# A change to a kernel

A Trainium2 kernel in Tile. Each change is traced through the code before it is run; then its result is given, and at the end why.

## The inputs

From the reference program:

~~~python
kernel_name = 'mk_pixart_seq_d1_seqx_r4_5fe24f'
~~~

The reference program's inputs, by name, type and shape:

~~~text
x: float32 [16, 256, 256]
cond_1024: float32 [16, 256]
ctx_1024: float32 [16, 256, 256]
L0_xcond_W_mod: float32 [256, 1536]
L0_xcond_b_mod: float32 [1536]
L0_xcond_W_qkv: float32 [256, 768]
L0_xcond_b_qkv: float32 [768]
L0_xcond_W_proj: float32 [256, 256]
L0_xcond_b_proj: float32 [256]
L0_xcond_W_qc: float32 [256, 256]
L0_xcond_b_qc: float32 [256]
L0_xcond_W_kvc: float32 [256, 512]
L0_xcond_b_kvc: float32 [512]
L0_xcond_W_cproj: float32 [256, 256]
L0_xcond_b_cproj: float32 [256]
L0_xcond_W_mlp1: float32 [256, 1024]
L0_xcond_b_mlp1: float32 [1024]
L0_xcond_W_mlp2: float32 [1024, 256]
L0_xcond_b_mlp2: float32 [256]
~~~

## The kernel

This version passes the check below. Parts that the changes do not touch are left out, as marked.

~~~python
from collections import defaultdict
from itertools import islice, zip_longest
from contextlib import ExitStack
import concourse.bass as bass
import concourse.tile as tile
from concourse import mybir
from concourse.masks import make_identity
from concourse._compat import with_exitstack
F32 = mybir.dt.float32
F32R = mybir.dt.float32r
AF = mybir.ActivationFunctionType
ALU = mybir.AluOpType
AX = mybir.AxisListType
P = 128
EPS = 1e-6
@with_exitstack
def pixart_block(
    ctx: ExitStack,
    tc: tile.TileContext,
    x, cond, ctxt,
    W_mod, b_mod, W_qkv, W_proj, b_proj, W_qc, W_kvc,
    W_cproj, b_cproj, W_mlp1, W_mlp2, b_mlp2, bias_rows,
    out,
):
    nc = tc.nc
    B, N, H = x.shape
    NH = 16
    HD = H // NH
    SCALE = HD ** -0.5
    NT = N // P
    KC = H // P
    MLP = W_mlp1.shape[1]
    NF = MLP // P
    class InOrder:
        def __init__(self, eng, on):
            self.eng, self.on = eng, on
        def __getattr__(self, op):
            f = getattr(self.eng, op)
            def issue(*a, **k):
                i = f(*a, **k)
                return tc.keep_in_program_order(i) if self.on else i
            return issue
    E_ = {'M': ((-46, -37, -26, -24, -20, -20, -18), (-26, -17, -10, -8, 1, 1, 1), (-3, 1, 4, 7, 9, 9, 9), (8, 11, 13, 15)), 'LN': {'s': 'pool', 'c': 'pool', 'q': 'pool'}, 'ON': (1, 1, 1), 'H': (7, 11, 14, 15), 'AP': 23, 'DV': (1, 2), 'E': (-14, -6, -2, 2), 'HP': (1, 0, 2), 'W1P': [(-9, 3), (-8, 3), (-7, 3), (-6, 3), (-4, 5), (-4, 7), (-3, 1), (-3, 5)], 'W2P': [(-4, 3), (-4, 7), (-3, 2), (-3, 4), (-3, 6), (-3, 7), (-2, 0), (-2, 2), (-2, 4), (-2, 6), (-1, 0)], 'PRE': 'z0qp z0kp load ld2 ld3 rest L0a L0b silu b9 brow turn b2 L0f scale hik lok T0t shift b1 T0h T0l hiq one0a loq hiv bk K0a K0m L1a L1n lov L2a L2b bq K0h K0x K0y L1e K0l K0s Q0a Q0m Q0h Q0x0 Q0y0a T1t Q0l Q0s0 Q0r ldm T1h V0a V0b z1qa T1l bv L2c z1kp L3a L3b L3p L3c K1a K1b', 'SL': {(-1, 0): 'Q1a Q1b K1x K1y K1l K1s', (-1, 1): 'T2t T2h T2p V1a Q1x Q1y Q1l Q1s', (-1, 2): 'V1b rest', (-1, 3): 'rest z2ka', (-1, 4): 'M0 rest one1 ld4', (-1, 5): 'K2a vone', (-1, 6): 'K2m z2qa', (-1, 7): 'cpm2 c1 one2', (0, 0): 'cpm0 rest', (0, 1): 'rest', (0, 4): 'rest', (1, 0): 'rest', (1, 2): 'rest', (1, 4): 'rest'}}
    PE = InOrder(nc.tensor, True)
    ACT, DVE, POOL, SP = (InOrder(e, True) for e in (nc.scalar, nc.vector, nc.gpsimd, nc.sync))
    const = ctx.enter_context(tc.tile_pool(name="const", bufs=1))
    work = ctx.enter_context(tc.tile_pool(name="work", bufs=2))
    dram = ctx.enter_context(tc.tile_pool(name="dram", bufs=2, space=bass.MemoryType.DRAM))
    psum = ctx.enter_context(tc.tile_pool(name="psum", bufs=2, space=bass.MemoryType.PSUM))
    LONG, SHORT = "gen", "tr"
    def ps_gen(name, tag=SHORT):
        return psum.tile([P, 512], F32, tag=tag, name=name, bufs=1 if tag == LONG else 3)
    zw = work.tile([P, 2, 256], F32, tag="R", name="zw", bufs=1)[:, 0]
    DVE.memset(zw, 0.0)
    wz = const.tile([P, P], F32, name="wz")
    DVE.memset(wz, 0.0)
    ident = const.tile([P, P], F32, name="ident")
    make_identity(nc, ident)
    mhalf = const.tile([P, 2], F32, name="mhalf")
    POOL.memset(mhalf, -0.5)
    def gap(pool, n, name):
        pool.tile([P, n // 4], F32, tag=name, name=name, bufs=1)
    APART = 16
    big, qks = [], []
    for i in range(3):
        if i == 2:
            gap(const, 64, "gap_w2")
        t = const.tile([P, 16 * N + APART], F32R, name=f"big{i}")
        big.append(t[:, :16 * N].rearrange("p (s a n) -> p s a n", s=2, n=N))
        qks.append([t[:, c:c + 8 * N].rearrange("p (a n) -> p a n", n=N) for c in (0, 8 * N + APART)])
    vts = [const.tile([P, NT, NH, 32], F32, name=f"v{i}") for i in range(3)]
    wt = const.tile([P, 16 * H + 2 * APART], F32R, name="wself")
    wself = wt[:, :16 * H].rearrange("p (a h) -> p a h", h=H)
    wtok = wt[:, 8 * H + 2 * APART:].rearrange("p (a h) -> p a h", h=H)
    cb = const.tile([P, H], F32, name="cb")
    ones = cb[:8]
    DVE.memset(ones, 1.0)
    sw = work.tile([P, 2, 256], F32, tag="y", name="sw", bufs=1)
# ... lines 79 to 82 left out
    ct_ = work.tile([B, 2, H], F32, tag="qkh", name="c_sb", bufs=3)
# ... lines 84 to 86 left out
    X = {}
    def tok(ap, b):
        return ap[b].rearrange("(t p) h -> p t h", p=P)
    def load_x(b):
        X[b] = work.tile([P, NT, H], F32, tag="x", name=f"x_{b}", bufs=6)
        SP.dma_start(X[b], tok(x, b))
    brow = const.tile([32, P], F32, name="brow")
    def stage(w_ap, c0, name, tag="pt", bufs=5, t=None, q=SP):
        if t is None:
            t = work.tile([P, KC, H], F32, tag=tag, name=name, bufs=bufs)
        q.dma_start(t, w_ap[:, c0:c0 + H].rearrange("(k p) c -> p k c", p=P))
        return t
    def apart(w):
        return w.rearrange("p k (q c) -> p k c q", c=KC)
    def chunks_of(w):
        return w.rearrange("p k (c q) -> p k c q", c=KC)
    def split(hi, lo, src, eng=POOL, hp=0):
        (DVE, POOL, ACT)[E_['HP'][hp]].tensor_copy(hi, src) if E_['HP'][hp] < 2 else ACT.copy(hi, src)
        eng.tensor_tensor(lo, src, hi, ALU.subtract)
    def stage_rows(t, w_ap):
        for i in range(4):
            r = i % 2 * P + i // 2 * 64
            SP.dma_start(t[32 * i:32 * i + 32], w_ap[r:r + 64].rearrange("(g q) c -> q g c", q=32))
    def wtile(name, c):
        return [const.tile([P, KC, c], F32R, name=f"{name}{s}") for s in ("h", "l")]
# ... lines 112 to 115 left out
    cpT = const.tile([P, 12, B], F32, name="cpT")
    bqkv = const.tile([P, 6, B], F32, name="bqkv")
    sc1 = const.tile([P, 2, 2, B], F32, name="sc1")
    bT = const.tile([P, 32], F32, name="bT")
    bP = const.tile([P, 2, 2, KC], F32, name="bP")
    sT = const.tile([P, KC, B], F32, name="sT")
    gd = dram.tile([B, 4, H], F32, name="gd", bufs=1)
    cd = dram.tile([1, H], F32, name="cd", bufs=1)
    st = psum.tile([P, 2, 512], F32, tag="st", name="st", bufs=1)
    sp = psum.tile([P, 2, 512], F32, tag="s", name="s", bufs=1)
    spots = []
    def cols(dst, src, rhs, bias, name, stack=False, more=0.0):
        pst = st[:, len(spots) % 2, 2 * B * len(spots):]
        spots.append(name)
        n = 0
        for w in src:
            for t in range(w.shape[2] // P):
                for k in range(KC):
                    PE.matmul(pst[:, n * B:n * B + P], w[:, k, t::2] if stack else w[:, k, t * P:(t + 1) * P], rhs[:, k],
                              start=(k == 0), stop=(k == KC - 1))
                n += 1
        DVE.scalar_tensor_tensor(dst, pst[:, :n * B].rearrange("p (n b) -> p n b", b=B), more,
                                 bias.unsqueeze(2).to_broadcast([P, n, B]), ALU.add, ALU.add)
    def busy(n, where):
        for _ in range(n):
            PE.matmul(where[:, :P], zw[:, :P], zw[:, :P], start=True, stop=True)
    ts = [work.tile([P, 2, KC, H], F32, tag="pt", name=f"wf{i}", bufs=5) for i in range(3)]
    wm0, wm1, wk, wq, wv = (ts[i // 2][:, i % 2] for i in range(5))
    dummy = const.tile([P, 2], F32, name="dummy")
    def f_load():
        X[0] = work.tile([P, NT, H], F32, tag="x", name="x_0", bufs=6)
        ACT.dma_start(X[0], tok(x, 0))
        for i, r in enumerate((BQKV, BQC)):
            ACT.dma_start(bP[:, i], bias_rows[r:r + 4].rearrange("(s r) (q c) -> (r q) s c", r=2, c=KC))
        stage(W_mod, H, "", t=wm1)
        SP.dma_start(brow, bias_rows)
        stage(W_qkv, H, "", t=wk)
        stage(W_mod, 0, "", t=wm0)
        stage(W_qkv, 0, "", t=wq)
        load_x(1)
        stage(W_qkv, 2 * H, "", t=wv)
    def f_silu():
        ACT.activation(dummy, mhalf, AF.Tanh)
        ACT.activation(th, c_sb, AF.Tanh, scale=0.5)
        DVE.scalar_tensor_tensor(th, th, 1.0, c_sb, ALU.add, ALU.mult)
    def f_turn():
        pst = st[:, 1, 480:]
        for k in range(KC):
            PE.transpose(pst[:, k * B:(k + 1) * B], th[:, k * P:(k + 1) * P], ident[:B, :B])
        for dst in (sw[:, :, :B], sT):
            ACT.mul(dst, pst[:, :KC * B].rearrange("p (k b) -> p k b", k=KC), 0.5)
    def f_brow():
        pst = sp[:, 1, :32]
        PE.transpose(pst[:, :32], brow, ident[:32, :32])
        ACT.copy(bT, pst[:, :32])
    def f_scale():
        cols(sc1[:, 0], [wm1], sw, bT[:, BMOD + 2:BMOD + 4], "scale", more=1.0)
    def f_shift():
        cols(shT[:, :, :B], [wm0], sw, bT[:, BMOD:BMOD + 2], "shift")
    def f_b(i):
        w = (wq, wk, wv)[i]
        cols(bqkv[:, 2 * i:2 * i + 2], [w], shT, bP[:, 0, i] if i < 2 else bT[:, BQKV + 4:BQKV + 6],
             "b" + "qkv"[i], i < 2)
    def f_hi(i):
        src, dst = (wq, wk, wv)[i], (Wq, Wk, Wv)[i][0]
        if i < 2:
            src, dst = apart(src), chunks_of(dst)
        ACT.copy(dst, src)
    def f_lo(i):
        w = (Wq, Wk, Wv)[i]
        if i < 2:
            POOL.tensor_tensor(chunks_of(w[1]), apart((wq, wk)[i]), chunks_of(w[0]), ALU.subtract)
        else:
            POOL.tensor_tensor(w[1], wv, w[0], ALU.subtract)
    def f_mod_load():
        for k, w in ((0, wm0), (2, wm1)):
            stage(W_mod, (3 + k // 2) * H, "", t=w)
    def f_mod(k):
        pst = ps_gen(f"cpm{k}", SHORT)
        for n in range(KC):
            for i in range(KC):
                PE.matmul(pst[:, n * B:(n + 1) * B], (wm0, wm1)[k // 2][:, i, n * P:(n + 1) * P], sT[:, i],
                          start=(i == 0), stop=(i == KC - 1))
        DVE.tensor_tensor(cpT[:, 6 + k:8 + k], pst[:, :KC * B].rearrange("p (n b) -> p n b", b=B),
                          bT[:, BMOD + 6 + k:BMOD + 8 + k].unsqueeze(2).to_broadcast([P, KC, B]), ALU.add)
        if k:
            DVE.tensor_scalar(sc1[:, 1], cpT[:, 8:10], 1.0, None, ALU.add)
    def setup_rest():
        gb = work.tile([B, 2, 2, H], F32, tag="pt", name="gb", bufs=5)
        gA, bb = gb[:, 0], gb[:, 1]
        cs = work.tile([1, 2, H], F32, tag="xg", name="cs")
# ... lines 207 to 213 left out
        pst = ps_gen("ps_ga")
# ... lines 215 to 219 left out
        pst = ps_gen("ps_pb")
# ... lines 221 to 228 left out
        pst = ps_gen("ps_cb")
# ... lines 230 to 251 left out
    def layernorm(src, name):
        o = Box()
        def stats():
            o.st = work.tile([P, NT, 6], F32, tag="bnst", bufs=4, name=f"st_{name}")
            for t in range(NT):
                DVE.bn_stats(o.st[:, t], src()[:, t])
        def rstd(power=True):
            o.mv = work.tile([P, NT, 2], F32, tag="bnmv", bufs=4, name=f"mv_{name}")
            for t in range(NT):
                DVE.bn_aggr(o.mv[:, t], o.st[:, t])
            o.rs = work.tile([P, NT], F32, tag="rstd", bufs=4, name=f"rs_{name}")
            if power:
                o.pow()
        def pow():
            POOL.tensor_scalar(o.rs, o.mv[:, :, 1], EPS, None, ALU.add)
            POOL.tensor_tensor(o.rs, o.rs, mhalf, ALU.pow)
        def apply(eng=E_['LN'].get(name[0])):
            o.xn = work.tile([P, NT, H], F32, tag="xn", name=f"xn_{name}", bufs=3)
            for t in range(NT):
                if eng == "act":
                    ACT.activation(o.xn[:, t], src()[:, t], AF.Identity, bias=o.nb[:, t:t + 1],
                                   scale=o.rs[:, t:t + 1])
                else:
                    (DVE if eng == "dve" else POOL).tensor_scalar(
                        o.xn[:, t], src()[:, t], o.mv[:, t, 0:1], o.rs[:, t:t + 1],
                        ALU.subtract, ALU.mult)
        def apply_half(t, eng=POOL):
            if t == 0:
                o.xn = work.tile([P, NT, H], F32, tag="xn", name=f"xn_{name}", bufs=3)
                eng.tensor_scalar(o.xn[:, t], src()[:, t], o.mv[:, t, 0:1], o.rs[:, t:t + 1],
                                   ALU.subtract, ALU.mult)
            else:
                ACT.activation(o.xn[:, t], src()[:, t], AF.Identity, bias=o.nb[:, t:t + 1],
                               scale=o.rs[:, t:t + 1])
        def rstd_bias():
            rstd(False)
            o.nb = work.tile([P, NT], F32, tag="rstd", name=f"nb_{name}", bufs=4)
            DVE.tensor_scalar(o.nb, o.mv[:, :, 0], -1.0, None, ALU.mult)
            pow()
            POOL.tensor_tensor(o.nb, o.nb, o.rs, ALU.mult)
        o.rstd_bias = rstd_bias
        def apply_bias():
            o.nb = work.tile([P, NT], F32, tag="rstd", name=f"nb_{name}", bufs=4)
            DVE.scalar_tensor_tensor(o.nb, o.mv[:, :, 0], -1.0, o.rs, ALU.mult, ALU.mult)
        o.apply_half, o.apply_bias = apply_half, apply_bias
        def stat(t):
            if t == 0:
                o.st = work.tile([P, NT, 6], F32, tag="bnst", bufs=4, name=f"st_{name}")
            DVE.bn_stats(o.st[:, t], src()[:, t])
        o.steps, o.pow, o.stat = [stats, rstd, apply], pow, stat
        return o
    def transposed(src, name, scale=None, pool=False):
        o = Box()
        def place():
            o.ps = ps_gen(f"psT_{name}", SHORT)
        def turn(fs=range(KC)):
            if len(fs) == KC:
                place()
            for f in fs:
                for t in range(NT):
                    PE.transpose(o.ps[:, f * N + t * P:f * N + (t + 1) * P],
                                 src()[:, t, f * P:(f + 1) * P], ident)
        def high():
            hi = work.tile([P, KC, N], F32R, tag="xTh", name=f"xTh_{name}", bufs=4)
            lo = work.tile([P, KC, N], F32R, tag="xTl", name=f"xTl_{name}", bufs=4)
            o.xT = (hi, lo)
            if scale is None:
                ACT.copy(hi.rearrange("p k n -> p (k n)"), o.ps)
            else:
                for f in range(KC):
                    ACT.activation(hi[:, f], o.ps[:, f * N:(f + 1) * N], AF.Identity, scale=scale[f])
        def low():
            hi, lo = o.xT
            if scale is None:
                DVE.tensor_tensor(lo.rearrange("p k n -> p (k n)"), o.ps,
                                  hi.rearrange("p k n -> p (k n)"), ALU.subtract)
            else:
                for f in range(KC):
                    DVE.scalar_tensor_tensor(lo[:, f], o.ps[:, f * N:(f + 1) * N], scale[f],
                                             hi[:, f], ALU.mult, ALU.subtract)
        def full():
            o.y = work.tile([P, KC, N], F32, tag="y", name=f"y_{name}", bufs=1)
            if scale is None:
                ACT.copy(o.y.rearrange("p k n -> p (k n)"), o.ps)
            else:
                for f in range(KC):
                    ACT.activation(o.y[:, f], o.ps[:, f * N:(f + 1) * N], AF.Identity, scale=scale[f])
        def rest_pool():
            hi, lo = o.xT
            POOL.tensor_tensor(lo, o.y, hi, ALU.subtract)
        def low_pool():
            full()
            rest_pool()
        o.full, o.rest_pool, o.place = full, rest_pool, place
        o.parts = [turn, high, low]
        o.low_pool = low_pool
        o.turn, o.high, o.low = turn, high, low_pool if pool else low
        return o
    def mm3(dst, W, f, xT):
        n = 0
        for k in range(KC):
            for a, b in ((W[0], xT[0]), (W[0], xT[1]), (W[1], xT[0])):
                PE.matmul(dst, a[:, k, f * P:(f + 1) * P], b[:, k],
                          start=(n == 0), stop=(n == 3 * KC - 1))
                n += 1
    def mm3_tok(dst, xT, t, W, kn=KC, start=True, stop=True):
        n = 0
        for k in range(kn):
            for a, b in ((xT[0], W[0]), (xT[0], W[1]), (xT[1], W[0])):
                PE.matmul(dst, a[:, k, t * P:(t + 1) * P], b[:, k],
                          start=(start and n == 0), stop=(stop and n == 3 * kn - 1))
                n += 1
    def lane(o, half):
        rows = slice(half * 64, half * 64 + 64)
        for low in (False, True):
            for f in range(2):
                for k in range(KC):
                    for a, b in (((1, 0),) if low else ((0, 0), (0, 1))):
                        xT, W = o.src.xT, o.W
                        x_, w_ = xT[a][rows, k], W[b][rows, k]
                        if o.tok:
                            x_ = x_[:, f * P:(f + 1) * P]
                        else:
                            w_ = w_[:, f * P:(f + 1) * P]
                        PE.matmul(o.ps[:, f * N:(f + 1) * N], *((x_, w_) if o.tok else (w_, x_)),
                                  start=o.fresh, stop=(half == 1 and low and k == KC - 1),
                                  skip_group_check=True)
                        o.fresh = False
                        yield
    def lanes(x, y):
        if x:
            x.ps, x.fresh = ps_gen(f"ps_{x.name}", LONG if x.tok else SHORT), True
        return zip_longest(*(lane(o, half) for half, o in enumerate((x, y)) if o))
    def run(steps, n=12):
        for _ in islice(steps, n):
            pass
    def to_stack(W, src, bias, dst, which, name):
        o = Box()
        lo_row = (2, 1)[which]
        o.W, o.src, o.tok, o.name = W, src, False, name
        def first():
            o.ps = ps_gen(f"ps_{name}", SHORT)
            mm3(o.ps[:, 0:N], W, 0, src.xT)
        def third():
            mm3(o.ps[:, N:], W, 1, src.xT)
        def second():
            third()
            high()
        def high():
            o.hi = work.tile([P, KC, N], F32R, tag="qkh", name=f"h_{name}", bufs=3)
            for f in range(KC):
                ACT.activation(o.hi[:, f], o.ps[:, f * N:(f + 1) * N], AF.Identity, bias=bias[f])
        def low():
            if name == "k0":
                gap(work, 64, "gap_l")
            o.lo = work.tile([P, KC, N], F32R, tag="qkl", name=f"l_{name}", bufs=3)
            if name == "k0":
                gap(work, 192, "gap_mx")
            for f in range(KC):
                DVE.scalar_tensor_tensor(o.lo[:, f], o.ps[:, f * N:(f + 1) * N], bias[f], o.hi[:, f],
                                         ALU.add, ALU.subtract)
        def low_pool():
            o.lo = work.tile([P, KC, N], F32R, tag="qkl", name=f"l_{name}", bufs=3)
            y = work.tile([P, KC, N], F32, tag="y", name=f"y_{name}", bufs=1)
            for f in range(KC):
                ACT.activation(y[:, f], o.ps[:, f * N:(f + 1) * N], AF.Identity, bias=bias[f])
            POOL.tensor_tensor(o.lo, y, o.hi, ALU.subtract)
        def send(part, q=SP):
            row = (0, 3 - lo_row, lo_row)[part]
            q.dma_start(dst[row:row + 4 * 31 + 1:4].bitcast(F32), (o.hi if part < 2 else o.lo).bitcast(F32))
        def send_some(part, gs, q=SP):
            row, src = (0, 3 - lo_row, lo_row)[part], o.hi if part < 2 else o.lo
            for g in gs:
                q.dma_start(dst[row:row + 4 * 31 + 1:4, 2 * g:2 * g + 2].bitcast(F32),
                            src[g:g + 4 * 31 + 1:4].bitcast(F32))
# ... lines 427 to 432 left out
        o.send_low = lambda: send(2)
        o.steps = [first, second]
        return o
    def to_v(W, src, vt, name):
        o = Box()
        o.W, o.src, o.tok, o.name = W, src, True, f"v_{name}"
        def first():
            o.ps = ps_gen(f"psv_{name}", LONG)
            mm3_tok(o.ps[:, 0:H], src.xT, 0, W)
        def second():
            mm3_tok(o.ps[:, H:], src.xT, 1, W)
            keep()
        def keep():
            ACT.copy(vt[:, :, :, 0:2 * HD:2], o.ps.rearrange("p (t h i) -> p t h i", t=NT, h=NH))
        o.steps = [first, second]
# ... lines 448 to 450 left out
    G = {}
    X2d = dram.tile([B, N, H], F32, name="x2d", bufs=1)
    def load(u):
        if u.kind == "s":
            load_x(u.b)
        else:
            u.ct = work.tile([P, NT, H], F32, tag="c", name=f"c_{u.b}")
            SP.dma_start(u.ct, tok(ctxt, u.b))
    def bc_t(ap):
        return ap.unsqueeze(1).to_broadcast([P, NT, H])
    def build_pre(u):
        b = u.b
        u.mx = None
        if u.kind == "s":
            ln = layernorm(lambda: X[b], f"s{b}")
            u.ln = [ln]
            T = transposed(lambda: ln.xn, f"s{b}", [sc1[:, 0, f, b:b + 1] for f in range(KC)])
# ... lines 468 to 481 left out
    def build_post(u):
        b, name = u.b, f"{u.kind}{u.b}"
        W = Wp if u.kind == "s" else Wcp
        o = Box()
        def begin():
            if u.kind == "c":
                return
            G[b] = work.tile([P, 2, H], F32, tag="g", name=f"g_{b}", bufs=3)
            SP.dma_start(G[b].rearrange("p a h -> p (a h)"),
                         gd[b, 0:2].rearrange("a h -> (a h)").partition_broadcast(P))
        def gate():
            if u.kind == "c":
                return
            o.xg = work.tile([P, NT, H], F32, tag="xg", name=f"xg_{b}")
            POOL.tensor_tensor(o.xg, X[b], bc_t(G[b][:, 1]), ALU.add)
        def pull_sums(G):
            if G == 0:
                o.U = work.tile([P, KC, N], F32, tag="U", name=f"U_{name}")
                o.S = work.tile([P, 32], F32, tag="S", name=f"S_{name}")
            SP.dma_start(o.S[64 * G:64 * G + 64], u.oT[1:98:32, G])
        def pull_values(G):
            SP.dma_start(o.U[64 * G:64 * G + 64], u.oT[0:P - 1:2, G])
        def pull(G):
            pull_sums(G)
            pull_values(G)
        o.pull_sums, o.pull_values = pull_sums, pull_values
        def recip():
            DVE.reciprocal(o.S, o.S)
        def spread():
            o.rd = dram.tile([2, 4, 2 * N], F32, tag="rd", name=f"rd_{name}")
            SP.dma_start(o.rd, o.S)
        def back():
            o.R = work.tile([P, KC, N], F32, tag="R", name=f"R_{name}", bufs=1)
            SP.dma_start(o.R, o.rd.rearrange("g h n -> (g h) n").unsqueeze(1).to_broadcast([8, HD, 2 * N]))
        def norm(eng=POOL):
            eng.tensor_tensor(o.U, o.U, o.R, ALU.mult)
        aT = Box()
        def high(eng=POOL):
            aT.xT = [work.tile([P, KC, N], F32R, tag=f"xT{c}", name=f"xT{c}_a{name}", bufs=4) for c in "hl"]
            eng.tensor_copy(aT.xT[0], o.U)
        def low(eng=POOL):
            eng.tensor_tensor(aT.xT[1], o.U, aT.xT[0], ALU.subtract)
        def proj(t, tag=LONG):
            if t == 0:
                o.ps = ps_gen(f"psP_{name}", tag)
            mm3_tok(o.ps[:, t * H:(t + 1) * H], aT.xT, t, W)
        def end():
            t1 = work.tile([P, NT, H], F32, tag="t1", name=f"t1_{name}")
            o.t1 = t1
            ACT.copy(t1.rearrange("p t h -> p (t h)"), o.ps)
        def add():
            t1 = o.t1
            if u.kind == "s":
                POOL.tensor_tensor(t1, t1, bc_t(G[b][:, 0]), ALU.mult)
                X1[b] = work.tile([P, NT, H], F32, tag="x1", name=f"x1_{b}", bufs=6)
                POOL.tensor_tensor(X1[b], o.xg, t1, ALU.add)
            else:
                POOL.tensor_tensor(t1, t1, X1[b], ALU.add)
                o.out = t1
        def store():
            if u.kind == "c":
                SP.dma_start(tok(X2d, b), o.out)
        o.W, o.src, o.tok, o.name = W, aT, True, f"P_{name}"
        o.begin, o.gate, o.proj, o.end, o.add, o.store = begin, gate, proj, end, add, store
        o.pull, o.recip, o.spread, o.back, o.norm, o.high, o.low = pull, recip, spread, back, norm, high, low
        o.added = False
        u.post = o
    def heads(g):
        return [(par, 2 * g + j) for j in range(2) for par in range(2)]
    turn_of_s = [0]
    def s_tile(u, g, par, t, bank=None, home=sp):
        alone = bank is None
        if alone:
            turn_of_s[0] ^= 1
            bank = turn_of_s[0]
        apart = isinstance(home, tuple)
        for j in range(2):
            PE.matmul((home[bank] if apart else home[:, bank])[:, j * N:(j + 1) * N],
                      u.q[par * 64:par * 64 + 63, 2 * g + j, t * P:(t + 1) * P],
                      u.k[par * 64:par * 64 + 63, 2 * g + j, :], start=True, stop=True)
            if j == 0:
                yield
        if u.mx is None:
            u.mx = work.tile([P, 2, 2, 4, NT], F32, tag="mx", name=f"mx_{u.n}", bufs=3)
        mx = u.mx.rearrange("p f r a t -> p r f a t")
        a = slice(2 * (g % 2), 2 * (g % 2) + 2)
        if alone or apart:
            src = home[bank] if apart else sp[:, bank]
            DVE.tensor_reduce(mx[:, par, g // 2, a, t], src.rearrange("p (j n) -> p j n", j=2),
                              AX.X, ALU.max)
        elif bank == 1:
            DVE.tensor_reduce(mx[:, :, g // 2, a, t], home.rearrange("p r (j n) -> p r j n", j=2),
                              AX.X, ALU.max)
        yield
    def m_part(u, hf, pst=None):
        m_row(u, hf, m_turn(u, hf, pst))
    def m_turn(u, hf, pst=None):
        if pst is None:
            pst = ps_gen(f"psm_{u.n}_{hf}", SHORT)
        PE.transpose(pst[:16, :P], u.mx[:, hf].rearrange("p r a t -> p (r a t)"), ident)
        return pst
    def m_row(u, hf, pst):
        m = work.tile([16, P], F32R, tag="m", name=f"m_{u.n}_{hf}", bufs=1)
        ACT.mul(m, pst[:16, :P], -1.0)
        SP.dma_start(u.q[63:P:64, 4 * hf:4 * hf + 4, :].bitcast(F32), m.bitcast(F32))
    def t_part(u, pair, par):
        for c in range(NT):
            PE.matmul(st[:, par, c * N:(c + 1) * N],
                      u.k[par * 64:par * 64 + 64, pair, c * P:(c + 1) * P],
                      u.q[par * 64:par * 64 + 64, pair, :], start=True, stop=True)
            if c == 0:
                yield
        yield
    def exp(u, pair):
        u.pt[pair] = work.tile([P, 2, NT, N], F32, tag="pt", name=f"pt_{u.n}_{pair}", bufs=5)
        ACT.activation(u.pt[pair].rearrange("p r c n -> p (r c n)"), st.rearrange("p r n -> p (r n)"),
                       AF.Exp, scale=SCALE)
    later = []
    def exps():
        for f in later:
            f()
        later.clear()
    def in_turn(*pieces):
        for _ in range(2):
            for f in pieces:
                next(f)
    def av_part(u, g):
        if g % 2 == 0:
            u.po = ps_gen(f"o_{u.n}_{g}", SHORT).rearrange("p (g n) -> p g n", g=2)
        for c in range(NT):
            for h in range(4):
                par, pair = h // 2, 2 * g + h % 2
                PE.matmul(u.po[h * 32:(h + 1) * 32, g % 2], u.v[:, c, par * 8 + pair], u.pt[pair][:, par, c],
                          start=(c == 0), stop=(c == NT - 1), tile_position=(0, h * 32))
        if g == 3:
            o_out(u, 1)
    def o_out(u, half):
        if True:
            if half == 0:
                u.oT = work.tile([P, 2, 2, N], F32, tag="oT", name=f"oT_{u.n}", bufs=1)
            ACT.copy(u.oT[:, half].rearrange("p g n -> p (g n)"), u.po.rearrange("p g n -> p (g n)"))
    AHEAD = 5
    seq = [("s", b) for b in range(AHEAD)]
    for b in range(B):
        if b + AHEAD < B:
            seq.append(("s", b + AHEAD))
        seq.append(("c", b))
    units = []
    for n, (kind, b) in enumerate(seq):
        u = Box()
        u.n, u.kind, u.b = n, kind, b
        u.v = vts[n % 3]
        u.q, u.k = qks[n % 3]
        u.pt = {}
        u.ready = False
        units.append(u)
    nu = len(units)
    M = {}
    order = [0] + list(range(2, B)) + [1]
    def mlp_load(b):
        m = M[b] = Box()
        m.h, m.hT = {}, {}
        m.xt = work.tile([P, NT, H], F32, tag="x", name=f"x2_{b}", bufs=6)
        SP.dma_start(m.xt, tok(X2d, b))
        m.ln = layernorm(lambda: m.xt, f"m{b}")
    def mlp_bias(b):
        POOL.tensor_tensor(M[b].xt, M[b].xt, bc_t(cb), ALU.add)
    def mlp_stats(b):
        M[b].ln.steps[0]()
        M[b].ln.steps[1]()
    def mlp_apply(b):
        M[b].ln.steps[2]("pool" if b < 2 else "dve")
    def mlp_residual(b):
        m = M[b]
        m.g = work.tile([P, 2, H], F32, tag="g", name=f"gm_{b}", bufs=3)
        SP.dma_start(m.g.rearrange("p a h -> p (a h)"),
                     gd[b, 2:4].rearrange("a h -> (a h)").partition_broadcast(P))
        m.xg = work.tile([P, NT, H], F32, tag="xg", name=f"xmg_{b}")
        DVE.tensor_tensor(m.xg, m.xt, bc_t(m.g[:, 1]), ALU.add)
    def mlp_T(b):
        m = M[b]
        pst = m.ps = ps_gen(f"psT_m{b}", SHORT if b == 2 else LONG)
        for f in range(KC):
            for t in range(NT):
                PE.transpose(pst[:, f * N + t * P:f * N + (t + 1) * P],
                             m.ln.xn[:, t, f * P:(f + 1) * P], ident)
    def mlp_xT(b, f):
        m = M[b]
        if f == 0:
            m.y = work.tile([P, KC, N], F32, tag="y", name=f"xTf_m{b}", bufs=1)
            m.xT = [work.tile([P, KC, N], F32R, tag=f"xT{c}", name=f"xT{c}_m{b}", bufs=4) for c in "hl"]
        y, (hi, lo), src = m.y, m.xT, m.ps[:, f * N:(f + 1) * N]
        DVE.tensor_scalar(y[:, f], src, sc1[:, 1, f, b:b + 1], cpT[:, 6 + f, b:b + 1], ALU.mult, ALU.add)
        if b not in E_['DV']:
            ACT.activation(hi[:, f], src, AF.Identity, bias=cpT[:, 6 + f, b:b + 1], scale=sc1[:, 1, f, b:b + 1])
        elif f == KC - 1:
# ... lines 678 to 680 left out
    def mlp_x0(b):
        mlp_xT(b, 0)
    def mlp_x1(b):
        mlp_xT(b, 1)
    NCH = NF // 2
    def in_values(i, t):
        return vts[i][:, t].rearrange("p h i -> p (h i)").rearrange("p (j n) -> p j n", j=2)
    def mlp_first(b, c, park=None):
# ... lines 689 to 691 left out
        if park is not None:
            if isinstance(park[0], str):
                kept = work.tile([P, 2, N], F32, tag=park[0], name=f"hk_{b}_{c}", bufs=park[1])
# ... lines 695 to 703 left out
        M[b].h[c] = ph
    def mlp_ahead(b, c):
        ph = M[b].h.pop(c)
        hf = work.tile([P, 2, N], F32, tag="pt", name=f"hf_{b}_{c}", bufs=5)
        hh, hl = (big[0][:, i, 2 * c:2 * c + 2] for i in range(2))
        ACT.activation(hf, ph, AF.Gelu_apprx_tanh)
        yield
        ACT.activation(hh, ph, AF.Gelu_apprx_tanh)
        POOL.tensor_tensor(hl, hf, hh, ALU.subtract)
        M[b].hT[c] = (hh, hl)
        yield
    def mlp_gelu(b, c):
# ... lines 716 to 718 left out
        hf = work.tile([P, 2, N], F32, tag="pt", name=f"hf_{b}_{c}", bufs=5)
        hh = work.tile([P, 2, N], F32R, tag="qkh", name=f"hh_{b}_{c}", bufs=3)
        hl = work.tile([P, 2, N], F32R, tag="qkl", name=f"hl_{b}_{c}", bufs=3)
# ... lines 722 to 729 left out
        M[b].hT[c] = (hh, hl)
    def mlp_second(b, c):
# ... lines 732 to 740 left out
        elif c == NCH - 1:
            t1 = work.tile([P, NT, H], F32, tag="t1", name=f"mt_{b}")
            for t in range(NT):
                DVE.tensor_tensor(t1[:, t], m.po[t], m.g[:, 0], ALU.mult)
            y = work.tile([P, NT, H], F32, tag="x1", name=f"y_{b}", bufs=6)
            DVE.tensor_tensor(y, m.xg, t1, ALU.add)
            SP.dma_start(tok(out, b), y)
    def mlp_last(b):
        m = M[b]
        t1 = work.tile([P, NT, H], F32, tag="t1", name=f"mt_{b}")
        y = work.tile([P, NT, H], F32, tag="x1", name=f"y_{b}", bufs=6)
        for t in range(NT):
            DVE.tensor_tensor(t1[:, t], m.po[t], m.g[:, 0], ALU.mult)
            DVE.tensor_tensor(y[:, t], m.xg[:, t], t1[:, t], ALU.add)
            SP.dma_start(tok(out, b)[:, t], y[:, t])
    W1P, W2P = E_['W1P'], E_['W2P']
    W1 = [wself[:, 8 * i:8 * i + 8].rearrange("p (k c) h -> p k (c h)", k=KC) for i in range(2)]
    W2 = [big[2][:, 0], big[2][:, 1]]
    def mlp_w1():
        wf = []
        SP.dma_start(cb, cd[0].partition_broadcast(P))
        for j in range(4):
            wf.append(stage(W_mlp1, j * H, f"w1_{j}", "x", 6))
            yield
        for j in range(4):
            c = slice(j * H, (j + 1) * H)
            split(W1[0][:, :, c], W1[1][:, :, c], wf[j], hp=1)
            yield
    def mlp_w2():
        wgm = stage(W_mod, 5 * H, "wgm", "g", 3)
        gB, bb = [work.tile([B, 2, H], F32, tag="c", name=n) for n in ("gB", "bb2")]
# ... lines 772 to 775 left out
        for j in range(4):
            wf.append(work.tile([P, 2, H], F32, tag="x", name=f"w2_{j}", bufs=6))
            SP.dma_start(wf[j], W_mlp2[j * H:(j + 1) * H].rearrange("(k p) c -> p k c", p=P))
            yield
        pst = ps_gen("ps_gm")
# ... lines 781 to 792 left out
    at = defaultdict(list)
    w1, w2, rest = mlp_w1(), mlp_w2(), setup_rest()
    u0, u1 = units[:2]
    def one_rows(i, q=SP):
        for par in range(2):
            q.dma_start(qks[i][1][par * 64 + 63:par * 64 + 64].bitcast(F32), ones)
# ... lines 799 to 834 left out
    for n in range(3):
        for h, c in enumerate("qk"):
            for e, q in (("", DVE), ("p", POOL)):
                word[f"z{n}{c}{e}"] = lambda n=n, h=h, q=q: q.memset(qks[n][h].bitcast(F32), 0.0)
# ... lines 839 to 841 left out
    for n in range(40):
        word[f"b{n}"] = lambda n=n: busy(n, sp[:, 0])
        word[f"d{n}"] = lambda n=n: busy(n, ps_gen("ps_warm", SHORT))
        word[f"c{n}"] = lambda n=n: busy(n, st[:, 1])
    for n in (2, 3, 4):
        word[f"ld{n}"] = lambda n=n: load(units[n])
    u3 = units[3]
    for k, f in zip("abpc", (u3.ln[0].steps[0], lambda: u3.ln[0].steps[1](False), u3.ln[0].pow, u3.ln[0].steps[2])):
        word["L3" + k] = f
    word["ldm"], word["cpm0"], word["cpm2"] = f_mod_load, lambda: f_mod(0), lambda: f_mod(2)
    word["M0"] = lambda: m_part(u0, 0)
    word["rest"] = lambda: next(rest, None)
    word["vone"] = lambda: [POOL.memset(v[:, :, :, 1:2 * HD:2], 1.0) for v in vts]
    for n, f in (("load", f_load), ("silu", f_silu), ("turn", f_turn), ("brow", f_brow),
                 ("scale", f_scale), ("shift", f_shift)):
        word[n] = f
    for i in range(3):
        for n, f in (("b", f_b), ("hi", f_hi), ("lo", f_lo)):
            word[n + "qkv"[i]] = lambda f=f, i=i: f(i)
    for w in E_['PRE'].split():
        word[w]()
    for p, ws in E_['SL'].items():
        at[p] += [word[w] for w in ws.split()]
    ACT.on, POOL.on, SP.on = E_['ON']
    at_end = defaultdict(list)
    def end(p, f, *a):
        at_end[p // 16 - 1, p % 16].append(lambda: f(*a))
    for b, ps in enumerate(E_['M']):
        for p, f in zip(ps, (mlp_load, mlp_bias, mlp_stats, mlp_apply, mlp_T, mlp_x0, mlp_x1)):
            end(p, f, b)
    for c, p in enumerate(E_['E']):
        end(p, mlp_first, 0, c, ((2, 0), (2, 1), ("x1", 6), (0, 0))[c])
    for c, p in enumerate(E_['H']):
        end(p, mlp_first, 1, c, (("c", 2), ("x1", 6))[c // 2])
    def unit(n):
        return units[n] if 0 <= n < nu else None
    def visit(n, k, home=sp, between=None):
        v, e = unit(n + 1), k
        s = []
        if v:
            s = [s_tile(v, e // 2, par, e % 2, par, home) for par in range(2)]
        if n < 0:
            in_turn(*s)
            return
        t = [t_part(units[n], k, par) for par in range(2)]
        in_turn(*s)
        if between:
            between()
        in_turn(*t)
        later.append(lambda: exp(units[n], k))
    def spare(n, gate=True):
        p1, _, p3 = (v and v.post for v in map(unit, (n - 1, n - 2, n - 3)))
        if p3 and not p3.added:
            p3.add()
        if p1 and gate:
            p1.gate()
    def beat(n, k):
        if n < 0:
            visit(n, k, (st, sp)[k % 2])
            return
        cur, prev, nxt = unit(n), unit(n - 1), unit(n + 1)
        q2, q3, q4 = (v if v and v.n >= m else None
                      for v, m in zip(map(unit, (n + 2, n + 3, n + 4)), (1, 2, 3)))
        p1, p2, p3 = (v and v.post for v in map(unit, (n - 1, n - 2, n - 3)))
        alone = n > nu - 3
        lc = q4 if q4 and q4.kind == "c" else None
        ls = q4 if q4 and q4.kind == "s" else None
        lx = q3 if q3 and q3.kind == "c" else None
        late = lc and lc.b in (0, B - 1)
        if k == 0 and q2:
            q2.K.high()
            q2.K.send_high()
        if k == 2 and q2 and n:
            q2.V.keep()
        if k == 4 and q2:
            q2.Q.high()
            q2.Q.send_high()
        if k == 6:
            if q2 and not n:
                q2.V.keep()
            if p2 and not alone:
                p2.end()
        kp = None
        if k == 5 and lx and n:
            kp = lanes(q3.K, None if alone else p2)
        visit(n, k, between=kp and (lambda: run(kp, 2)))
        if k == 0:
            exps()
            if prev:
                av_part(prev, 3)
            if q3 and q3.ready:
                q3.T[0].place()
                pst = m_turn(cur, 1, q3.T[0].ps[:, N:])
                q3.T[0].turn((0,))
            else:
                pst = m_turn(cur, 1)
            if prev:
                p1.pull_sums(1)
            m_row(cur, 1, pst)
            if q2:
                q2.K.low()
                q2.K.send_low()
            if p2:
                p2.norm()
                p2.high()
                p2.low()
        elif k == 1:
            exps()
            run(lanes(q2 and q2.Q, q2 and n and q2.V))
            if prev:
                p1.pull_values(1)
            if lc:
                lc.ln[0].steps[0]()
            if lx:
                if lx.b in (0, B - 1):
                    lx.ln[1].steps[0]()
                lx.ln[1].steps[1]()
                lx.ln[1].steps[2]()
        elif k == 2:
            exps()
            if cur:
                av_part(cur, 0)
            if q3:
                q3.T[0].turn((1,) if q3.ready else (0, 1))
            if ls:
                ls.ln[0].steps[0]()
            elif prev:
                p1.recip()
                p1.spread()
            if not (q3 and q3.kind == "c"):
                spare(n)
        elif k == 3:
            if q3:
                q3.T[0].high()
            exps()
            if q3 and q3.kind == "c" and n < nu - 4:
                q3.T[0].full()
            if alone and p2:
                p2.proj(0)
                p2.proj(1)
            elif n:
                run(lanes(p2, q2 and q2.Q))
            else:
                run(lanes(q2.V, q2.Q))
            if q3 and q3.kind == "s":
                q3.T[0].low()
            if prev and ls:
                p1.recip()
                p1.spread()
            if lx and n == nu - 4:
                lx.T[0].parts[2]()
        elif k == 4:
            exps()
            if alone:
                p2.end()
            if cur:
                av_part(cur, 1)
            if lx:
                lx.T[1].turn()
            if nxt:
                m_part(nxt, 0, st[:, 0] if lx else None)
            if q2:
                q2.Q.low()
                q2.Q.send_low()
            if q3 and q3.kind == "c":
                if n < nu - 4:
                    q3.T[0].rest_pool()
                spare(n, not lc)
            if ls:
                ls.ln[0].steps[1]()
                ls.ln[0].steps[2]()
                ls.ready = True
        elif k == 5:
            exps()
            run(kp or lanes(q3 and q3.K, (None if alone else p2) if n else q2.V))
            if cur:
                o_out(cur, 0)
            if lc:
                lc.ln[0].steps[1]()
                lc.ln[0].steps[2]()
                lc.ready = True
            if prev:
                p1.back()
            v = unit(n + 5)
            if v and v.kind == "c":
                load(v)
        elif k == 6:
            exps()
            if lx:
                lx.T[1].high()
            if cur:
                cur.post.begin()
                av_part(cur, 2)
                cur.post.pull(0)
            if q3 and p2:
                q3.vk = lanes(q3.V, q3.K)
                run(q3.vk, 1)
            if p3:
                p3.store()
            if lx:
                if lc:
                    p1.gate()
                    if not late:
                        lc.ln[1].steps[0]()
        elif k == 7:
            exps()
            if lx:
                lx.T[1].parts[2]()
            run(q3.vk if q3 and p2 else lanes(q3 and q3.V, q3 and q3.K))
            if late:
                p2.add()
                p2.added = True
            elif lc and not lx:
                lc.ln[1].steps[0]()
            v = unit(n + 5)
            if v and v.kind == "s":
                load(v)
            if n == nu - 1:
                p2.add()
                p2.store()
    for n in range(-1, nu):
        ACT.on = E_['ON'][0] or n >= nu - 1
        for k in range(8):
            beat(n, k)
            for f in at[n, k]:
                f()
            if (n - nu, k) in W1P:
                next(w1, None)
            if (n - nu, k) in W2P:
                next(w2, None)
            for q in (2 * k, 2 * k + 1):
                for f in at_end[n - nu, q]:
                    f()
    last = units[-1]
    ACT.activation(dummy, mhalf, AF.Gelu_apprx_tanh)
    av_part(last, 3)
    o, o1 = last.post, units[-2].post
    pst = iter([lambda: o.pull(1), lambda: [f(DVE) for f in (o1.norm, o1.high, o1.low)],
                lambda: (o.recip(), o.spread()), lambda: o1.proj(0, SHORT), lambda: o1.proj(1),
                lambda: (o1.end(), o1.add(), o1.store(), o.back()), lambda: None,
                o.norm, o.high, o.low, lambda: None,
                lambda: o.proj(0, SHORT), lambda: o.proj(1), lambda: (o.end(), o.add(), o.store())])
    chunks = [(b, c) for b in order for c in range(NCH)]
    own = len(chunks) - NCH
    ahead = (f for c in range(NCH) for f in mlp_ahead(1, c))
    mlp_first(*chunks[4])
    mlp_gelu(*chunks[0])
    next(pst)()
    mlp_first(*chunks[5])
    next(pst)()
    for i, (b, c) in enumerate(chunks):
        ACT.on = i < E_['AP']
        if i + 1 < len(chunks):
            mlp_gelu(*chunks[i + 1])
# ... lines 1096 to 1118 left out
_P = 'L0_xcond_'
_INS = ['x', 'cond_1024', 'ctx_1024'] + [_P + n for n in (
    'W_mod', 'b_mod', 'W_qkv', 'W_proj', 'b_proj', 'W_qc', 'W_kvc',
    'W_cproj', 'b_cproj', 'W_mlp1', 'W_mlp2', 'b_mlp2')] + ['bias_rows']
_OUTS = [((16, 256, 256), 'float32')]
def _layout(inputs):
    import numpy as _np
    def heads_inner(a):
        s = a.shape
        return a.reshape(s[:-1] + (s[-1] // 128, 8, 16)).swapaxes(-1, -2).reshape(s)
# ... lines 1129 to 1136 left out
def kernel(**inputs):
# ... lines 1138 to 1144 left out
    for name, a in _layout(inputs).items():
        arrays[f"in_{name}_dram"] = a
        args.append(nc.dram_tensor(f"in_{name}_dram", a.shape, _mybir.dt.from_np(a.dtype), kind="ExternalInput").ap())
    for i, (shape, dtype) in enumerate(_OUTS):
        dt = _mybir.dt.from_np(_np.dtype(dtype))
        args.append(nc.dram_tensor(f"out_{i}_dram", shape, dt, kind="ExternalOutput").ap())
# ... lines 1151 to 1155 left out
~~~

## The check

Each version is built for the chip and then run in the instruction-level simulator with its race detector on. The run must end, and the outputs must be finite and agree with the reference within bounds. A version can fail by a data race, a semaphore race, a deadlock, NaN or inf, wrong values, a read of memory that it has not written, or a refusal by the build. The simulator fills memory that was never written with NaN and refuses most reads of bytes that still belong to an earlier tile. Tile gives a tile its slot at its first write; tiles of one tag take their slots in the order in which the code first writes them, while other ready work may be reordered; a deadlock over slots is found when the kernel is built. The race detector takes semaphore waits and drains, with what follows from them, as order. Queue order serves between TensorE's matmuls and transposes, except in the row-tile case below; on another engine it does not order a compute instruction's write after an earlier compute instruction's read, whatever the distance. It also counts as data races, when nothing orders them, two engines on one PSUM bank and 32-partition quadrant, reads included; two matmuls from different row tiles of one tiling mode into one bank and quadrant; and two Pool instructions in which different Q7 cores both read or both write the same 16 partitions, the cores being counted from each operand's start partition. A wait on an engine's compute instruction covers its earlier compute instructions. Most reads of SBUF or PSUM bytes last written under another tensor's name are refused, padding included.

## Change 1, to the kernel above

~~~diff
--- before.py
+++ after.py
@@ -40,7 +40,7 @@
                 i = f(*a, **k)
                 return tc.keep_in_program_order(i) if self.on else i
             return issue
-    E_ = {'M': ((-46, -37, -26, -24, -20, -20, -18), (-26, -17, -10, -8, 1, 1, 1), (-3, 1, 4, 7, 9, 9, 9), (8, 11, 13, 15)), 'LN': {'s': 'pool', 'c': 'pool', 'q': 'pool'}, 'ON': (1, 1, 1), 'H': (7, 11, 14, 15), 'AP': 23, 'DV': (1, 2), 'E': (-14, -6, -2, 2), 'HP': (1, 0, 2), 'W1P': [(-9, 3), (-8, 3), (-7, 3), (-6, 3), (-4, 5), (-4, 7), (-3, 1), (-3, 5)], 'W2P': [(-4, 3), (-4, 7), (-3, 2), (-3, 4), (-3, 6), (-3, 7), (-2, 0), (-2, 2), (-2, 4), (-2, 6), (-1, 0)], 'PRE': 'z0qp z0kp load ld2 ld3 rest L0a L0b silu b9 brow turn b2 L0f scale hik lok T0t shift b1 T0h T0l hiq one0a loq hiv bk K0a K0m L1a L1n lov L2a L2b bq K0h K0x K0y L1e K0l K0s Q0a Q0m Q0h Q0x0 Q0y0a T1t Q0l Q0s0 Q0r ldm T1h V0a V0b z1qa T1l bv L2c z1kp L3a L3b L3p L3c K1a K1b', 'SL': {(-1, 0): 'Q1a Q1b K1x K1y K1l K1s', (-1, 1): 'T2t T2h T2p V1a Q1x Q1y Q1l Q1s', (-1, 2): 'V1b rest', (-1, 3): 'rest z2ka', (-1, 4): 'M0 rest one1 ld4', (-1, 5): 'K2a vone', (-1, 6): 'K2m z2qa', (-1, 7): 'cpm2 c1 one2', (0, 0): 'cpm0 rest', (0, 1): 'rest', (0, 4): 'rest', (1, 0): 'rest', (1, 2): 'rest', (1, 4): 'rest'}}
+    E_ = {'M': ((-46, -37, -26, -24, -20, -20, -18), (-26, -17, -10, -8, 1, 1, 1), (-3, 1, 4, 7, 9, 9, 9), (8, 11, 13, 15)), 'LN': {'s': 'pool', 'c': 'pool', 'q': 'pool'}, 'ON': (1, 1, 1), 'H': (7, 11, 14, 15), 'AP': 23, 'DV': (1, 2), 'E': (-14, -6, -2, 2), 'HP': (1, 0, 2), 'BT': (1, 2), 'W1P': [(-9, 3), (-8, 3), (-7, 3), (-6, 3), (-4, 5), (-4, 7), (-3, 1), (-3, 5)], 'W2P': [(-4, 3), (-4, 7), (-3, 2), (-3, 4), (-3, 6), (-3, 7), (-2, 0), (-2, 2), (-2, 4), (-2, 6), (-1, 0)], 'PRE': 'z0qp z0kp load ld2 ld3 rest L0a L0b silu b9 brow turn b2 L0f scale hik lok T0t shift b1 T0h T0l hiq one0a loq hiv bk K0a K0m L1a L1n lov L2a L2b bq K0h K0x K0y L1e K0l K0s Q0a Q0m Q0h Q0x0 Q0y0a T1t Q0l Q0s0 Q0r ldm T1h V0a V0b z1qa T1l bv L2c z1kp L3a L3b L3p L3c K1a K1b', 'SL': {(-1, 0): 'Q1a Q1b K1x K1y K1l K1s', (-1, 1): 'T2t T2h T2p V1a Q1x Q1y Q1l Q1s', (-1, 2): 'V1b rest', (-1, 3): 'rest z2ka', (-1, 4): 'M0 rest one1 ld4', (-1, 5): 'K2a vone', (-1, 6): 'K2m z2qa', (-1, 7): 'cpm2 c1 one2', (0, 0): 'cpm0 rest', (0, 1): 'rest', (0, 4): 'rest', (1, 0): 'rest', (1, 2): 'rest', (1, 4): 'rest'}}
     PE = InOrder(nc.tensor, True)
     ACT, DVE, POOL, SP = (InOrder(e, True) for e in (nc.scalar, nc.vector, nc.gpsimd, nc.sync))
     const = ctx.enter_context(tc.tile_pool(name="const", bufs=1))
@@ -311,6 +311,14 @@
                 for t in range(NT):
                     PE.transpose(o.ps[:, f * N + t * P:f * N + (t + 1) * P],
                                  src()[:, t, f * P:(f + 1) * P], ident)
+        def half(h):
+            rows = slice(64 * h, 64 * h + 64)
+            for f in range(KC):
+                for t in range(NT):
+                    c = f * N + t * P + 64 * h
+                    PE.transpose(o.ps[:, c:c + 64], src()[rows, t, f * P:(f + 1) * P], ident[rows, rows])
+                    yield
+        o.half = half
         def high():
             hi = work.tile([P, KC, N], F32R, tag="xTh", name=f"xTh_{name}", bufs=4)
             lo = work.tile([P, KC, N], F32R, tag="xTl", name=f"xTl_{name}", bufs=4)
@@ -381,7 +389,15 @@
     def lanes(x, y):
         if x:
             x.ps, x.fresh = ps_gen(f"ps_{x.name}", LONG if x.tok else SHORT), True
-        return zip_longest(*(lane(o, half) for half, o in enumerate((x, y)) if o))
+        return weave(*pair_of(x, y))
+    def pair_of(x, y):
+        return [lane(o, half) if o else iter(()) for half, o in enumerate((x, y))]
+    def weave(*gens):
+        return zip_longest(*gens)
+    def turning(T, h, beside):
+        t = T.half(h)
+        for f in (t, beside, t, t, beside, t):
+            next(f)
     def run(steps, n=12):
         for _ in islice(steps, n):
             pass
@@ -580,9 +596,16 @@
             pst = ps_gen(f"psm_{u.n}_{hf}", SHORT)
         PE.transpose(pst[:16, :P], u.mx[:, hf].rearrange("p r a t -> p (r a t)"), ident)
         return pst
+    def m_halves(u, hf):
+        for h in range(2):
+            rows = slice(64 * h, 64 * h + 64)
+            PE.transpose(st[:16, h, :64], u.mx[rows, hf].rearrange("p r a t -> p (r a t)"), ident[rows, rows])
+        m_send(u, hf, st[:16, :, :64], lambda m: m.rearrange("p (h q) -> p h q", h=2))
     def m_row(u, hf, pst):
+        m_send(u, hf, pst[:16, :P], lambda m: m)
+    def m_send(u, hf, src, form):
         m = work.tile([16, P], F32R, tag="m", name=f"m_{u.n}_{hf}", bufs=1)
-        ACT.mul(m, pst[:16, :P], -1.0)
+        ACT.mul(form(m), src, -1.0)
         SP.dma_start(u.q[63:P:64, 4 * hf:4 * hf + 4, :].bitcast(F32), m.bitcast(F32))
     def t_part(u, pair, par):
         for c in range(NT):
@@ -605,7 +628,7 @@
         for _ in range(2):
             for f in pieces:
                 next(f)
-    def av_part(u, g):
+    def av_part(u, g, out=True):
         if g % 2 == 0:
             u.po = ps_gen(f"o_{u.n}_{g}", SHORT).rearrange("p (g n) -> p g n", g=2)
         for c in range(NT):
@@ -613,7 +636,7 @@
                 par, pair = h // 2, 2 * g + h % 2
                 PE.matmul(u.po[h * 32:(h + 1) * 32, g % 2], u.v[:, c, par * 8 + pair], u.pt[pair][:, par, c],
                           start=(c == 0), stop=(c == NT - 1), tile_position=(0, h * 32))
-        if g == 3:
+        if g == 3 and out:
             o_out(u, 1)
     def o_out(u, half):
         if True:
@@ -889,6 +912,7 @@
             between()
         in_turn(*t)
         later.append(lambda: exp(units[n], k))
+    held = []
     def spare(n, gate=True):
         p1, _, p3 = (v and v.post for v in map(unit, (n - 1, n - 2, n - 3)))
         if p3 and not p3.added:
@@ -921,23 +945,33 @@
                 q2.V.keep()
             if p2 and not alone:
                 p2.end()
-        kp = None
-        if k == 5 and lx and n:
-            kp = lanes(q3.K, None if alone else p2)
-        visit(n, k, between=kp and (lambda: run(kp, 2)))
+        between = None
+        if k in (1, 5):
+            x, y, T = ((q2 and q2.Q, q2 and n and q2.V, q3 and q3.ready and q3.T[0]) if k == 1 else
+                       (q3 and q3.K, (None if alone else p2) if n else q2.V, lx and lx.T[1]))
+            if T:
+                T.place()
+            if x:
+                x.ps, x.fresh = ps_gen(f"ps_{x.name}", LONG if x.tok else SHORT), True
+            a, b = pair_of(x, y)
+            steps = weave(a, b)
+            if T:
+                turning(T, 0, b)
+                held.append((T, a))
+            between = lambda: run(steps, E_['BT'][0] if T else E_['BT'][1])
+        elif held:
+            between = lambda: turning(held[0][0], 1, held.pop()[1])
+        visit(n, k, between=between)
+        def rest_of():
+            run(steps, 10 - E_['BT'][0] if held else 12)
         if k == 0:
             exps()
             if prev:
-                av_part(prev, 3)
-            if q3 and q3.ready:
-                q3.T[0].place()
-                pst = m_turn(cur, 1, q3.T[0].ps[:, N:])
-                q3.T[0].turn((0,))
-            else:
-                pst = m_turn(cur, 1)
+                av_part(prev, 3, False)
+            m_halves(cur, 1)
             if prev:
+                o_out(prev, 1)
                 p1.pull_sums(1)
-            m_row(cur, 1, pst)
             if q2:
                 q2.K.low()
                 q2.K.send_low()
@@ -947,7 +981,7 @@
                 p2.low()
         elif k == 1:
             exps()
-            run(lanes(q2 and q2.Q, q2 and n and q2.V))
+            rest_of()
             if prev:
                 p1.pull_values(1)
             if lc:
@@ -961,8 +995,8 @@
             exps()
             if cur:
                 av_part(cur, 0)
-            if q3:
-                q3.T[0].turn((1,) if q3.ready else (0, 1))
+            if q3 and not q3.ready:
+                q3.T[0].turn()
             if ls:
                 ls.ln[0].steps[0]()
             elif prev:
@@ -996,10 +1030,8 @@
                 p2.end()
             if cur:
                 av_part(cur, 1)
-            if lx:
-                lx.T[1].turn()
             if nxt:
-                m_part(nxt, 0, st[:, 0] if lx else None)
+                m_halves(nxt, 0)
             if q2:
                 q2.Q.low()
                 q2.Q.send_low()
@@ -1013,7 +1045,7 @@
                 ls.ready = True
         elif k == 5:
             exps()
-            run(kp or lanes(q3 and q3.K, (None if alone else p2) if n else q2.V))
+            rest_of()
             if cur:
                 o_out(cur, 0)
             if lc:
@@ -1035,7 +1067,7 @@
                 cur.post.pull(0)
             if q3 and p2:
                 q3.vk = lanes(q3.V, q3.K)
-                run(q3.vk, 1)
+                run(q3.vk, 0 if lx else 1)
             if p3:
                 p3.store()
             if lx:
~~~

### Trace

1. The hunks in order.
- `E_` gains `'BT': (1, 2)`.
- `transposed` gains `half(h)`: four transposes of 64 token rows into 64 columns of `o.ps` (tag "tr").
- `lanes` is split into `pair_of` and `weave`. New `turning` pulls `t, beside, t, t, beside, t`.
- `m_halves` does two 64-row transposes into `st[:16, h, :64]` (banks 0 and 1 of `st`). `m_send` holds the ACT multiply and the DMA.
- `av_part` gets an `out` flag.
- A `held` list is added.
- In the head of `beat`, k = 1 and 5 allocate `T.ps`, then `x.ps`, and issue `turning(T, 0, b)` before `visit`. The second half runs in the `between` of the next beat.
- k = 0 uses `m_halves` and moves `o_out(prev, 1)` behind it.
- k = 1 and 5 call `rest_of`. k = 2 turns only when not ready. k = 4 drops `lx.T[1].turn()` and uses `m_halves`.
- k = 6 runs 0 steps of `q3.vk` when `lx` is set.

2. Constants: N = H = 256, NT = KC = 2, B = 16. `seq` holds 16 "s" and 16 "c" units, so nu = 32. One `lane` yields 2·2·2 + 2·2·1 = 12 matmuls, which agrees with `n=12`. PSUM holds gen 1 + tr 3 + st 2 + s 2 = 8 banks, unchanged.

3. Shapes of `half`. The input is `[64, 128]` and the output `[128, 64]` at columns `f*256 + t*128 + 64h`. For h = 0 these are 0, 128, 256 and 384; for h = 1 they are 64, 192, 320 and 448. All 512 columns are covered once. `ident[rows, rows]` starts at the input's partition, as the Trainium skill page "TensorE: Matmul & The Clock Gate" demands for a row tile. `turning` calls `next(t)` four times against four yields. In `m_halves` the input is `[64, 16]`, the output `[16, 64]`, and `m` viewed as `(h q)` restores token order.

4. Generator counts with T set. At k = 1, b gives 2 steps in `turning`. `between` runs 1 pair and `rest_of` runs 9 pairs, because `held` is non-empty. Then b has 12 and a has 10. At k = 2 `turning(..., 1, a)` takes the last 2 of a. `held[0][0]` is evaluated before `held.pop()`, so the order is sound. Without T, 2 + 12 steps exhaust both lanes.

5. Can `next(b)` meet `iter(())`? At k = 1, y is `q2 and n and q2.V`, which is false at n = 0, where q3 is unit 3. The printed lines set `ready` only at k = 4 (`ls`) and k = 5 (`lc`) of beats with n ≥ 0, and `beat(-1)` returns early. Unit 3 is therefore not ready, and T is false. The word table at lines 799 to 834 is left out. At k = 5, `lx` needs unit n+3 of kind "c". The first such is unit 6 (n = 3), where p2 exists. The last is unit 31 (n = 28), while `alone` begins at n = 30. No empty lane is pulled.

6. Do readers come after the delayed a steps? `q2.Q` half 0 finishes at k = 2, and half 1 runs at k = 3 in `lanes(p2, q2.Q)`. `q3.K` half 0 finishes in the `between` of k = 6, before `q3.vk` is built, and half 1 is drained at k = 7 with `run` of 12. `T[0].high()` at k = 3 follows the second half at k = 2. `lx.T[1].high()` at k = 6 follows `visit`. `p2.end()` at k = 6 follows the 12 steps of b at k = 5. `fresh` sets `start` only on the first write of each bank.

7. Row tiles into one bank. The skill page "PSUM — Partial Sum Buffer" warns that writes from different row tiles into one bank and quadrant collide unless synchronised. `T.ps` takes h = 0 (rows 0–63) before the `visit` of k = 1 and h = 1 (rows 64–127) in the `between` of k = 2. Both write all 128 partitions of one bank, and no reader of `T.ps` lies between them. Order can only come through waits. Between the two halves lie the `t_part` writes of k = 1 into `st`, then `exp` reading them, which waits on those matmuls and so covers the h = 0 transposes. However, the `between` of k = 2 is issued before the `t_part` of k = 2, the first matmul that waits for that `exp`.

8. Is there another wait before that `between`? `s_tile` of k = 2 writes `sp`, which needs the `tensor_reduce` of k = 1 to be finished. That reduce waited on the `s_tile` matmuls of k = 1, which come after `turning(T, 0, b)` in PE program order. A wait on those covers the earlier transposes. So the h = 1 half is ordered after h = 0 whenever v = unit(n+1) exists, which holds whenever q3 does. The same chain holds for k = 5 to 6.

9. Lane banks. `x.ps` half 0 now ends in the `between` of k = 2, after that beat's `s_tile`. Half 1 begins at k = 3, after the `s_tile` of k = 3. That one waits on the reduce of k = 2, whose matmuls precede the two late steps and do not cover them. But `t_part` of k = 3 waits on `exp` of k = 2, which waited on `t_part` of k = 2, issued after `between`. The case is covered.

10. At k = 6 the late K steps (rows 0–63) are followed in the same beat by `run(q3.vk, ...)`. With `lx` the count is 0, so no half-1 write follows them. At k = 7, `t_part` waits on `exp` of k = 6 first, which closes it. At k = 5, b (p2, rows 64–127) now starts before `visit`; its half 0 ran at the end of k = 3. `t_part` of k = 4 follows that half, `exp` of k = 4 waits on it, and the `m_halves` transposes at k = 4 wait on that `exp` before overwriting `st`. At k = 1, V's half 0 dates from k = 6 of the earlier beat (its half 1 role differs), and `m_halves` at k = 0 gives the same chain.

11. Correction to step 10: V half 0 drains at k = 7. `t_part` of k = 0, `exp`, then `m_halves` still cover it. With `nxt` absent, T is absent too.

12. `m_halves` on `st`. Rows 0–63 go to bank 0 and rows 64–127 to bank 1, the same parity as `t_part`. `exp` reads before them and `ACT.mul` after; `st` is one tile with tracked accesses. The next `t_part` waits for the multiply. ACT order at k = 0 is exp, mul, `o_out`, which has no cycle.

13. Slots of "tr" (3). At k = 1, `po` was freed by `o_out` at k = 0 and K's bank by `high`/`low` at k = 0. T and Q take slots, and `po` takes the third at k = 2. At k = 3 T is freed, and p2 uses LONG. At k = 4 Q is freed. At k = 5, T[1] and K join `po`, making three, and `o_out(cur, 0)` frees `po` before the new `po` at k = 6. Extra `ps_gen` calls in `at` (`cpm0`, `rest`, w2, `mlp_first`, `mlp_T`) have bodies partly left out. They are short-lived, and the `psm` tiles they competed with are gone.

14. Weighing. No fault was followed to a failure. The riskiest access is the h = 1 transposes into `T.ps` across row tiles. The `s_tile` write of `sp`, which waits on the previous `tensor_reduce`, closes it. Residual risk lies in slot pressure on "tr" near the end and in the new 64-row transpose form. The forecast is a pass.

Verdict before the run: it passes the check (chance of passing: 62 in 100).

### Result

The version passed the check. It also gave the right result on a Trainium2 chip.

## Why change 1 passed

A near version failed with a data race:

~~~text
PsumBankConflict: PSUM bank conflict (core 0): PE WRITE(psT_s4_843) and the earlier PE WRITE(psT_s4_843) both use PSUM bank 4, partitions 0-31, and nothing orders them: the earlier instruction is PE instruction #392 and engine PE is only synchronized with PE instructions through #377. PSUM collision: two Tensor Engine matmuls from different row tiles (stationary operands at SBUF partitions 0 and 64, tiling mode 64x128) write the same PSUM bank quadrant (partitions 0-127 and 0-127) without ordering. The PE array runs different row tiles of one tiling mode concurrently; on trn2 this is NRT error 1004 (PSUM_COLLISION) at 4 or more fp32 columns per matmul and silently wrong sums at 1-2 columns.
[cut]
~~~

From that version to this one (the hunks that bear on the fault; 4 others are left out):

~~~diff
--- before.py
+++ after.py
@@ -387,13 +387,16 @@
                         o.fresh = False
                         yield
-    def lanes(x, y, T=None):
-        if T:
-            T.place()
+    def lanes(x, y):
         if x:
             x.ps, x.fresh = ps_gen(f"ps_{x.name}", LONG if x.tok else SHORT), True
-        a, b = (lane(o, half) if o else () for half, o in enumerate((x, y)))
-        if T:
-            a, b = chain(T.half(0), a), chain(b if y else repeat(None, 16), T.half(1))
-        return zip_longest(a, b)
+        return weave(*pair_of(x, y))
+    def pair_of(x, y):
+        return [lane(o, half) if o else iter(()) for half, o in enumerate((x, y))]
+    def weave(*gens):
+        return zip_longest(*gens)
+    def turning(T, h, beside):
+        t = T.half(h)
+        for f in (t, beside, t, t, beside, t):
+            next(f)
     def run(steps, n=12):
         for _ in islice(steps, n):
@@ -910,4 +913,5 @@
         in_turn(*t)
         later.append(lambda: exp(units[n], k))
+    held = []
     def spare(n, gate=True):
         p1, _, p3 = (v and v.post for v in map(unit, (n - 1, n - 2, n - 3)))
@@ -942,10 +946,23 @@
             if p2 and not alone:
                 p2.end()
-        steps = None
-        if k == 1:
-            steps = lanes(q2 and q2.Q, q2 and n and q2.V, q3 and q3.ready and q3.T[0])
-        elif k == 5:
-            steps = lanes(q3 and q3.K, (None if alone else p2) if n else q2.V, lx and lx.T[1])
-        visit(n, k, between=steps and (lambda: run(steps, 2)))
+        between = None
+        if k in (1, 5):
+            x, y, T = ((q2 and q2.Q, q2 and n and q2.V, q3 and q3.ready and q3.T[0]) if k == 1 else
+                       (q3 and q3.K, (None if alone else p2) if n else q2.V, lx and lx.T[1]))
+            if T:
+                T.place()
+            if x:
+                x.ps, x.fresh = ps_gen(f"ps_{x.name}", LONG if x.tok else SHORT), True
+            a, b = pair_of(x, y)
+            steps = weave(a, b)
+            if T:
+                turning(T, 0, b)
+                held.append((T, a))
+            between = lambda: run(steps, E_['BT'][0] if T else E_['BT'][1])
+        elif held:
+            between = lambda: turning(held[0][0], 1, held.pop()[1])
+        visit(n, k, between=between)
+        def rest_of():
+            run(steps, 10 - E_['BT'][0] if held else 12)
         if k == 0:
             exps()
@@ -965,5 +982,5 @@
         elif k == 1:
             exps()
-            run(steps, 32)
+            rest_of()
             if prev:
                 p1.pull_values(1)
~~~

The weak place is `T.ps`. `half(0)` (rows 0–63) and `half(1)` (rows 64–127) write all 128 partitions of one bank, and no reader lies between them. The message states the rule: writes from different row tiles of one tiling mode into one bank quadrant need an order. The Trainium skill page "PSUM — Partial Sum Buffer" agrees.

In the near version `chain(T.half(0), a)` and `chain(b ..., T.half(1))` put both halves into one beat. `run(steps, 2)` issued two of the four half-0 transposes before `t_part`. `run(steps, 32)` issued the other two, and `half(1)` eight lane pairs later, with no wait covering them. The message shows this on `psT_s4_843`, partitions 0 and 64: the earlier write is #392, and order reaches only #377. Unit 4 is `q3` at n = 1, the first beat with `q3.ready`. Which two transposes collided is not named; likely one of the late half-0 pair and the first of half 1.

Here `turning(T, 0, b)` issues all four half-0 transposes before `visit`. `turning(held[0][0], 1, held.pop()[1])` is the next beat's `between`, called after `in_turn(*s)`. Those `s_tile` matmuls overwrite `sp`, so they wait for the previous `DVE.tensor_reduce`. That reduce waited on matmuls issued after half 0, and a wait covers the engine's earlier instructions.

The trace in hindsight. The forecast was right. Steps 7 and 8 decided it: they named the row-tile hazard on `T.ps` and closed it through `sp` and `tensor_reduce`.

Step 10 said V's half 0 "dates from k = 6". At most 1 of its 12 steps runs there, 0 with `lx`, and the rest at k = 7. Step 11 corrected this.

Step 13 said the `psm` tiles "are gone". One remains, through `word["M0"]` and `m_part(u0, 0)`. It also put all the extra `ps_gen` calls in `at`: `w2` runs by `W2P`, `mlp_first` and `mlp_T` by `at_end`, and `mlp_T` takes "tr" only for b = 2. Its "short-lived" was a guess resting on partly left-out bodies, and step 5 rested partly on the left-out word table.

The build settles the slot pressure on "tr". The chip run gave the right result with the 64-row transposes.

To carry over. When a change splits PE writes into row-tile halves of one tiling mode that share one PSUM bank and quadrant, find a wait or an explicit drain before the first write of the second half that covers the last write of the first half. PE queue order and matmuls issued in between do not give that order.
